# A change to a kernel

A Trainium2 kernel in Tile for eight cores. Each change is traced through the code before it is run; then its result is given, and at the end why.

## The inputs

From the reference program:

~~~python
kernel_name = 'mk_macaron_d1_jaxref_r8_d07b52'
~~~

The reference program's inputs, by name, type and shape, before any split over the cores:

~~~text
L0_attn_x: bfloat16 [4, 1024, 128]
L0_attn_w_qkv: bfloat16 [128, 384]
L0_attn_w_proj: bfloat16 [128, 128]
L0_ffn_router_w: bfloat16 [128, 14]
L0_ffn_rms_w: bfloat16 [14, 128]
L0_ffn_w1: bfloat16 [14, 128, 256]
L0_ffn_w2: bfloat16 [14, 256, 128]
L0_ffn_rms_w_s: bfloat16 [2, 128]
L0_ffn_w1_s: bfloat16 [2, 128, 256]
L0_ffn_w2_s: bfloat16 [2, 256, 128]
~~~

## The kernel

This version passes the check below. Parts that the changes do not touch are left out, as marked.

~~~python
import math
import ml_dtypes
import numpy as np
import concourse.bass as bass
from concourse import mybir
from concourse.libnrt import PhysicalAddress, get_dma_mask_from_physical, logical_to_physical_core_id
F32 = mybir.dt.float32
BF16 = mybir.dt.bfloat16
U32 = mybir.dt.uint32
ACT = mybir.ActivationFunctionType
ALU = mybir.AluOpType
AX = mybir.AxisListType
EPS = 1e-5
RMS_EPS = 1.1920929e-07
GATE_EPS = 1e-9
NODE = 128
CHIP = 8
H, DH = 16, 8
FAR = -1024.0
EXP_RANGE = 82.0
SHIFT = -3.0
SCALE = DH ** -0.5
def input_shard_spec():
    return {"L0_attn_x": (("core_a", "core_b"), None, None)}
def _bf(a):
    return np.asarray(a, np.float32).astype(ml_dtypes.bfloat16)
def _split3(v):
    v = np.asarray(v, np.float64)
    hi = _bf(v).astype(np.float64)
    mid = _bf(v - hi).astype(np.float64)
    lo = _bf(v - hi - mid).astype(np.float64)
    return hi, mid, lo
def _tables():
    plain = np.array([2.0 ** (-0.5 * (i + 1)) for i in range(H)])
    hi, mid, lo = _split3(plain / SCALE)
# ... lines 36 to 42 left out
    for par in range(2):
# ... lines 44 to 63 left out
    for g in range(4):
        for r in range(4):
            h = 4 * g + r
            for j in range(2):
                sc[32 * r + 8 + 3 * j, g] = hi[h]
                sc[32 * r + 9 + 3 * j, g] = mid[h]
                sc[32 * r + 10 + 3 * j, g] = lo[h]
            sc[32 * r + 14, 4 + g] = -hi[h]
            sc[32 * r + 15, 4 + g] = SHIFT / SCALE
    kc = kc.reshape(2, 128, 1024)
    qc = qc[:, :, None, :] + sc[None, :, 0:4, None]
    lim = ((EXP_RANGE - 6.0 * plain) / (SCALE * 128 * 1.03)) ** 2
    gt = np.zeros((128, 130), np.float32)
    gt[:, 0:128] = np.kron(np.eye(16), np.ones((8, 8)))
    gt[:, 128] = np.repeat(lim ** 8, 8)
    gt[:, 129] = 1.0
    return kc, qc, mk, sc, tk, tq, gt, plain
def kernel(tc, ins, outs):
    nc = tc.nc
    x_in = ins["L0_attn_x"]
    out = outs[0]
    kc_np, qc_np, mk_np, sc_np, tk_np, tq_np, gt_np, slopes = _tables()
    kc_d = nc.inline_tensor(_bf(kc_np), name="kc_tab")
    qc_d = nc.inline_tensor(_bf(qc_np), name="qc_tab")
    mk_d = nc.inline_tensor(_bf(mk_np), name="mk_tab")
    idf_d = nc.inline_tensor(np.eye(128, dtype=np.float32), name="idf_tab")
    idb_d = nc.inline_tensor(_bf(np.eye(128)), name="idb_tab")
    sc_d = nc.inline_tensor(sc_np, name="sc_tab")
    tk_d = nc.inline_tensor(tk_np, name="tk_tab")
    tq_d = nc.inline_tensor(tq_np, name="tq_tab")
    gt_d = nc.inline_tensor(gt_np, name="gt_tab")
    misc_np = np.zeros((128, 24), np.float32)
    misc_np[:, 0:14] = np.arange(14)[None, :]
    misc_np[:, 16:20] = -0.5
    misc_d = nc.inline_tensor(misc_np, name="misc_tab")
    par = nc.sync.partition_id() % 2
    with (
        tc.sbuf_pool(name="const", bufs=1) as cp,
        tc.sbuf_pool(name="big", bufs=1) as bp,
        tc.sbuf_pool(name="work", bufs=2) as wp,
        tc.sbuf_pool(name="abuf", bufs=14) as ap_,
# ... lines 105 to 107 left out
    ):
        class Bank:
            def __init__(self, tag, offset, bufs):
                self.kw = dict(tag=tag, offset=offset, bufs=bufs)
            def tile(self, shape, dtype, name):
                return ps.tile(shape, dtype, name=name, **self.kw)
        pz = Bank("z", 0, 2)
        pS = Bank("S", 0, 3)
        pSa = [Bank("S%d" % i, 4096 * i, 1) for i in range(3)]
        pye = Bank("ye", 8192, 2)
        pacc = Bank("acc", 12288, 1)
        pm = Bank("m", 14336, 1)
        tl = cp.tile([128, 8], F32, name="tl")
        nc.vector.memset(tl[:], 0.0)
        nc.scalar.activation(tl[:], tl[:], ACT.Silu)
        warm = cp.tile([128, 512], BF16, name="warm")
        nc.vector.memset(warm[:], 0.0)
        vaug = bp.tile([128, 8, 16, 32], BF16, name="vaug")
        nc.gpsimd.memset(vaug[:], 1.0)
        obuf = bp.tile([128, 4, 4, 2, 128], BF16, name="obuf")
        nc.vector.memset(obuf[:], 0.0)
        xt = bp.tile([128, 4, 128], BF16, name="xt")
        xv = x_in[0].rearrange("(t p two) d -> two p t d", two=2, p=128)
        nc.sync.dma_start(xt[:], xv[bass.ds(par, 1)].squeeze(0))
        rms_b = cp.tile([16, 128], BF16, name="rms_b")
        nc.scalar.dma_start(rms_b[0:2, :], ins["L0_ffn_rms_w_s"][:])
        nc.scalar.dma_start(rms_b[2:16, :], ins["L0_ffn_rms_w"][:])
        idb = cp.tile([128, 128], BF16, name="idb")
        nc.scalar.dma_start(idb[:], idb_d[:])
        misc = cp.tile([128, 24], F32, name="misc")
        nc.sync.dma_start(misc[:], misc_d[:])
        w1 = bp.tile([128, 16, 256], BF16, name="w1")
        w2 = bp.tile([128, 16, 2, 128], BF16, name="w2")
        nc.scalar.dma_start(w1[:, 0:2], ins["L0_ffn_w1_s"][:].rearrange("e d f -> d e f"))
        nc.sync.dma_start(w1[:, 2:6], ins["L0_ffn_w1"][0:4].rearrange("e d f -> d e f"))
        idf = cp.tile([128, 128], F32, name="idf")
        nc.scalar.dma_start(idf[:], idf_d[:])
        rw_b = cp.tile([128, 14], BF16, name="rw_b")
        nc.scalar.dma_start(rw_b[:], ins["L0_ffn_router_w"][:])
        for a, b in ((4, 10), (10, 14)):
            nc.sync.dma_start(w1[:, 2 + a:2 + b], ins["L0_ffn_w1"][a:b].rearrange("e d f -> d e f"))
        nc.scalar.dma_start(w2[:, 0:2], ins["L0_ffn_w2_s"][:].rearrange("e (p c) d -> p e c d", c=2))
        for a, b in ((0, 4), (4, 10), (10, 14)):
            nc.sync.dma_start(w2[:, 2 + a:2 + b], ins["L0_ffn_w2"][a:b].rearrange("e (p c) d -> p e c d", c=2))
        wqkv = bp.tile([128, 3, 4, 4, 8], BF16, name="wqkv")
        nc.sync.dma_start(wqkv[:], ins["L0_attn_w_qkv"][:].rearrange("d (t g r k) -> d t g r k", t=3, g=4, r=4))
        qc = bp.tile([128, 4, 512], BF16, name="qc")
        nc.sync.dma_start(qc[:], qc_d[:][bass.ds(par, 1)].squeeze(0))
        kc = bp.tile([128, 2, 512], BF16, name="kc")
        nc.sync.dma_start(kc[:], kc_d[:].rearrange("two p (s n) -> two p s n", s=2)[bass.ds(par, 1)].squeeze(0))
        sc = cp.tile([128, 8], F32, name="sc")
        nc.sync.dma_start(sc[:], sc_d[:])
        gtab = cp.tile([128, 130], F32, name="gtab")
        nc.sync.dma_start(gtab[:], gt_d[:])
        mk = cp.tile([128, 64], BF16, name="mk")
        nc.sync.dma_start(mk[:], mk_d[:][bass.ds(par, 1)].squeeze(0))
        wpj = bp.tile([128, 128], BF16, name="wpj")
        nc.sync.dma_start(wpj[:], ins["L0_attn_w_proj"][:])
        def warmup(n):
            for _ in range(n):
                wz = pz.tile([128, 2, 512], F32, name="wz")
                nc.tensor.matmul(wz[:, 0], warm[:, 0:128], warm[:], start=True, stop=True)
        rmsT = cp.tile([128, 16], F32, name="rmsT")
        w1s = bp.tile([128, 16, 256], BF16, name="w1s")
        wqa = bp.tile([128, 2, 4, 4, 32], BF16, name="wqa")
        hown = bp.tile([128, 2, 256], BF16, name="hown")
        hpeer = bp.tile([128, 2, 256], BF16, name="hpeer")
        kaug = bp.tile([128, 4, 2, 512], BF16, name="kaug")
        qaug = bp.tile([128, 4, 512], BF16, name="qaug")
        x1 = bp.tile([128, 4, 128], F32, name="x1")
        x2 = bp.tile([128, 4, 128], F32, name="x2")
        def prep_w1(e, eng):
            eng.tensor_scalar(w1s[:, e], w1[:, e], rmsT[:, e:e + 1], None, ALU.mult)
        def ln_stats(src, n):
            mv = wp.tile([128, n, 2], F32, name="mv%d" % n)
            st = wp.tile([128, n, 6], F32, name="st%d" % n)
            for t in range(n):
                nc.vector.bn_stats(st[:, t], src[:, t])
            for t in range(n):
                nc.vector.bn_aggr(mv[:, t], st[:, t])
            return mv
        class Pre:
            pass
        def g_norm(p, src, n):
            mv = ln_stats(src, n)
            ab = wp.tile([128, 2, n], F32, name="ab%d" % n)
            nc.vector.tensor_scalar(ab[:, 1], mv[:, :, 1], 1.0 + RMS_EPS, RMS_EPS * EPS, ALU.mult, ALU.add)
            pw = wp.tile([128, 2, n], F32, name="pw%d" % n)
            nc.gpsimd.tensor_tensor(pw[:, 1], ab[:, 1], misc[:, 16:16 + n], ALU.pow)
            nc.vector.tensor_scalar(ab[:, 0], mv[:, :, 1], EPS, None, ALU.add)
            nc.gpsimd.tensor_tensor(pw[:, 0], ab[:, 0], misc[:, 16:16 + n], ALU.pow)
            yield
            xs = wp.tile([128, n, 128], F32, name="xs%d" % n)
            for t in range(n):
                nc.vector.tensor_scalar(xs[:, t], src[:, t], mv[:, t, 0:1], pw[:, 1, t:t + 1], ALU.subtract, ALU.mult)
            yield
            tp = pm.tile([128, n, 128], F32, name="tp%d" % n)
            for t in range(n):
                nc.tensor.transpose(tp[:, t], xs[:, t], idf[:])
                if n == 4:
                    warmup(1)
            if n == 4:
                warmup(2)
            h16 = wp.tile([128, 128 * n], BF16, name="h16_%d" % n)
            p.h16 = [h16[:, 256 * i:256 * i + 256] for i in range(n // 2)]
            tpf = tp[:].rearrange("p t n -> p (t n)")
            for i in range(n // 2):
                nc.vector.tensor_copy(p.h16[i], tpf[:, 256 * i:256 * i + 256])
            p.n = n
            p.hi = h16
            p.lo = wp.tile([128, 128 * n], BF16, name="lo%d" % n)
            nc.vector.tensor_tensor(p.lo[:], tpf, h16[:], ALU.subtract)
            p.ir = wp.tile([128, n], F32, name="ir%d" % n)
            nc.vector.tensor_tensor(p.ir[:], pw[:, 0], ab[:, 1], ALU.mult)
            nc.vector.tensor_tensor(p.ir[:], p.ir[:], pw[:, 1], ALU.mult)
        def g_gates(p):
            n = p.n
            W = lambda shape, dt, name: wp.tile(shape, dt, name="%s_%d" % (name, n))
            lp = pm.tile([128, n, 14], F32, name="lp%d" % n)
            for t in range(n):
                nc.tensor.matmul(lp[:, t], p.hi[:, 128 * t:128 * t + 128], rw_b[:], start=True, stop=False)
                nc.tensor.matmul(lp[:, t], p.lo[:, 128 * t:128 * t + 128], rw_b[:], start=False, stop=True)
            lg = W([128, n, 14], F32, "lg")
            nc.vector.tensor_tensor(lg[:], lp[:], p.ir[:].unsqueeze(2).to_broadcast([128, n, 14]), ALU.mult)
            m8 = W([128, n, 8], F32, "m8")
            i8 = W([128, n, 8], U32, "i8")
            for t in range(n):
                nc.vector.max(m8[:, t], lg[:, t])
            ee = W([128, n, 2, 14], F32, "ee")
            d = W([128, n, 14], F32, "d")
            nc.vector.tensor_tensor(d[:], lg[:], m8[:, :, 0:1].to_broadcast([128, n, 14]), ALU.subtract)
            for t in range(n):
                nc.vector.max_index(i8[:, t], m8[:, t], lg[:, t])
            yield
            th = W([128, n, 14], F32, "th")
            nc.scalar.activation(th[:], d[:], ACT.Tanh, scale=0.5)
            idx = W([128, n, 2], F32, "idx")
            nc.vector.tensor_copy(idx[:], i8[:, :, 0:2])
            io = misc[:, 0:14].unsqueeze(1).to_broadcast([128, n, 14])
            o1 = W([128, n, 14], F32, "o1")
            o2 = W([128, n, 14], F32, "o2")
            nc.vector.tensor_tensor(o1[:], io, idx[:, :, 0:1].to_broadcast([128, n, 14]), ALU.is_equal)
            nc.vector.tensor_tensor(o2[:], io, idx[:, :, 1:2].to_broadcast([128, n, 14]), ALU.is_equal)
            yield
            nc.vector.tensor_scalar(th[:], th[:], -1.0, 1.0, ALU.mult, ALU.add)
            nc.vector.tensor_tensor(o1[:], o1[:], o2[:], ALU.add)
            rc = W([128, n, 14], F32, "rc")
            nc.vector.reciprocal(rc[:], th[:])
            nc.vector.tensor_scalar(ee[:, :, 0], rc[:], 2.0, -1.0, ALU.mult, ALU.add)
            nc.vector.tensor_tensor(ee[:, :, 1], ee[:, :, 0], o1[:], ALU.mult)
            yield
            sm = W([128, n, 2], F32, "sm")
            nc.vector.tensor_reduce(sm[:], ee[:], AX.X, ALU.add)
            dn = W([128, n], F32, "dn")
            nc.vector.scalar_tensor_tensor(dn[:], sm[:, :, 0], GATE_EPS, sm[:, :, 1], ALU.mult, ALU.add)
            nc.vector.reciprocal(dn[:], dn[:])
            p.gt = W([128, n, 16], F32, "gt")
            nc.vector.memset(p.gt[:, :, 0:2], 0.5)
            nc.vector.scalar_tensor_tensor(p.gt[:, :, 2:16], ee[:, :, 1], 0.5, dn[:].unsqueeze(2).to_broadcast([128, n, 14]), ALU.mult, ALU.mult)
        def run(*gens):
            for g in gens:
                for _ in g:
                    pass
        def u_z(k, h16):
            z = pz.tile([128, 2, 2, 256], F32, name="z")
            for e in range(2):
                for c in range(2):
                    nc.tensor.matmul(z[:, e, c], w1s[:, 2 * k + e, c::2], h16, start=True, stop=True)
            a = ap_.tile([128, 2, 2, 256], BF16, name="a")
            nc.scalar.activation(a[:], z[:], ACT.Silu)
            return a
        def u_ye(k, a):
            ye = pye.tile([128, 2, 2, 128], F32, name="ye")
            for t in range(2):
                for e in range(2):
                    for c in range(2):
                        nc.tensor.matmul(
                            ye[:, t, e], a[:, e, c, 128 * t:128 * t + 128], w2[:, 2 * k + e, c],
                            start=(t == 0 and e == 0 and c == 0), stop=(c == 1), skip_group_check=True,
                        )
            return ye
        class Ffn:
            def __init__(self, s, y, xin, dst, pooled):
                self.s, self.y, self.xin, self.dst, self.pooled = s, y, xin, dst, pooled
                self.late = []
                self.first = s == 0
                self.c = xin if not pooled else None
                self.acc = None
            def prod(self, k, ye, gt):
                gv = gt[:, :, 2 * k:2 * k + 2].unsqueeze(3).to_broadcast([128, 2, 2, 128])
                if k in self.pooled:
                    pr = gp_.tile([128, 2, 2, 128], F32, name="prf")
                    nc.vector.tensor_tensor(pr[:], ye[:], gv, ALU.mult)
                    if self.acc is None:
                        self.acc = pr
                    else:
                        nc.gpsimd.tensor_tensor(self.acc[:], self.acc[:], pr[:], ALU.add)
                    if k == self.pooled[-1]:
                        self.c = wp.tile([128, 2, 128], F32, name="cpool")
                        nc.gpsimd.tensor_tensor(self.c[:], self.acc[:, :, 0], self.xin, ALU.add)
                        nc.gpsimd.tensor_tensor(self.c[:], self.c[:], self.acc[:, :, 1], ALU.add)
                else:
                    pr = gp_.tile([128, 2, 2, 128], BF16, name="prb")
                    nc.vector.tensor_tensor(pr[:], ye[:], gv, ALU.mult)
                    self.late.append((k, pr))
            def accum(self):
                for k, pr in self.late:
                    for e in range(2):
                        nc.tensor.matmul(self.y, idb[:], pr[:, :, e], start=self.first, stop=True, skip_group_check=True)
                        self.first = False
                self.late = []
            def fold(self):
                self.accum()
                nc.vector.tensor_tensor(self.dst, self.y, self.c if not self.pooled else self.c[:], ALU.add)
        def g_attn_h(s):
            mv = ln_stats(x1[:, 2 * s:2 * s + 2], 2)
            va = wp.tile([128, 2], F32, name="va")
            nc.vector.tensor_scalar(va[:], mv[:, :, 1], EPS, None, ALU.add)
            rs = wp.tile([128, 2], F32, name="rs")
            nc.gpsimd.tensor_tensor(rs[:], va[:], misc[:, 16:18], ALU.pow)
            yield
            hn = wp.tile([128, 2, 128], BF16, name="hn")
            for t in range(2):
                nc.vector.tensor_scalar(hn[:, t], x1[:, 2 * s + t], mv[:, t, 0:1], rs[:, t:t + 1], ALU.subtract, ALU.mult)
            yield
            tp = pm.tile([128, 256], BF16, name="tpb")
            for t in range(2):
                nc.tensor.transpose(tp[:, 128 * t:128 * t + 128], hn[:, t], idb[:])
            nc.vector.tensor_copy(hown[:, s], tp[:])
        def phys(logical):
            return logical_to_physical_core_id(logical, 0, trn_type="TRN2")
        def engines(src, dst, n, skip=0):
            free = get_dma_mask_from_physical(src, dst)
            got = [e for e in range(16) if free >> e & 1][skip:skip + n]
            assert len(got) == n, (src, dst, free)
            return sum(1 << e for e in got)
        def send_peer(cc, s):
            for arm in tc.SwitchCoreId([mybir.EngineType.Pool], n=NODE):
                me = arm.pa.phys
                base = arm.logical - arm.logical % CHIP
                peer = phys(base + ((arm.logical % CHIP) ^ 1))
                pa = PhysicalAddress.from_phys(peer)
                cc.remote_dma(
                    hpeer[:, s], hown[:, s], remote_sem=cc.sems[s], pid=pa.pnc, routing_id=pa.rid,
                    dma_engine_mask=engines(me, peer, 8),
                )
            cc.wait_inc(cc.sems[s], 8, acquire=[hpeer[:, s]])
        def send_root(cc, s, fin):
            for arm in tc.SwitchCoreId([mybir.EngineType.Pool], n=NODE):
                me = arm.pa.phys
                rank = arm.logical % CHIP
                root = phys(arm.logical - rank)
                pa = PhysicalAddress.from_phys(root)
                for t in range(2):
                    cc.remote_dma(
                        obuf[:, 2 * s + t, rank // 2, rank % 2], fin[:, t], remote_sem=cc.sems[2 + s], pid=pa.pnc, routing_id=pa.rid,
                        dma_engine_mask=engines(me, root, 4, 4 * t),
                    )
                if rank == 0:
                    cc.wait_inc(cc.sems[2 + s], 64, acquire=[obuf[:, 2 * s:2 * s + 2]])
        def ho(s):
            return hown[:, s].rearrange("p (a n) -> p a n", a=4)
        def hp(s):
            return hpeer[:, s].rearrange("p (a n) -> p a n", a=4)
        def do_q(s, g):
            qp = pm.tile([128, 256], F32, name="qp")
            nc.tensor.matmul(qp[:], wqa[:, 0, g].rearrange("d r k -> d (r k)"), hown[:, s], start=True, stop=True)
            nc.vector.tensor_tensor(qaug[:, g, 256 * s:256 * s + 256], qp[:], qc[:, g, 256 * s:256 * s + 256], ALU.add)
        def put_k(kp, s, g, last):
            wk = wqa[:, 1, g].rearrange("d r k -> d (r k)")
            nc.tensor.matmul(kp[:, :, 0], wk, ho(s), start=True, stop=last, skip_group_check=True)
            nc.tensor.matmul(kp[:, :, 1], wk, hp(s), start=False, stop=last, skip_group_check=True)
        def do_k(s, g):
            kp = pm.tile([128, 4, 2, 64], F32, name="kp")
            put_k(kp[:], s, g, True)
            nc.vector.scalar_tensor_tensor(
                kaug[:, g, s], kp[:].rearrange("p a b n -> p (a b n)"), sc[:, 4 + g:5 + g], kc[:, s], ALU.add, ALU.add)
        def do_v(s):
            wv = wqkv[:, 2].rearrange("d g r k -> d (g r k)")
            vp = pm.tile([128, 4, 16, 8], F32, name="vp")
            for i, hx in enumerate((ho(s), hp(s))):
                for b in range(4):
                    nc.tensor.matmul(vp[64 * i:64 * i + 64, b].rearrange("p h k -> p (h k)"), hx[:, b], wv, start=True, stop=True, tile_position=(0, 64 * i))
            nc.vector.tensor_copy(vaug[:, 4 * s:4 * s + 4, :, 0:8].rearrange("p b h k -> p (b h) k"), vp[:].rearrange("p b h k -> p (b h) k"))
        def s_units(s, gs):
            b = 4 * s
            units = []
            for g in gs:
                if s:
                    units.append((512, [(g, 0, 0, 256, 0), (g, 1, 0, 256, 256)], False))
                    units.append((512, [(g, 2, 0, 256, 0), (g, 3, 0, 256, 256)], False))
                units.append((512, [
                    (g, b, 0, 64, 192), (g, b + 1, 64, 64, 128), (g, b + 2, 128, 64, 64), (g, b + 3, 192, 64, 0),
                    (g, b, 64, 192, 256), (g, b + 2, 192, 64, 448)], True))
            units.append((256, [(gs[0], b + 1, 128, 128, 0), (gs[1], b + 1, 128, 128, 128)], False))
            return units
        def pv_pieces(pieces, masked):
            if not masked:
                return pieces
            g, kb, q0, w, o = pieces[0]
            return [(g, kb, 0, 256, o)] + pieces[1:4] + pieces[5:]
        def attention(done):
# ... lines 410 to 418 left out
            def pv(item):
                s, gs, n, tot, (wid, pieces, masked), P = item
                if (s, gs[0]) not in accs:
                    pair = pacc.tile([128, 2, 256], F32, name="acc")
# ... lines 423 to 432 left out
                if n == tot - 1:
                    for g in gs:
                        ab = wp.tile([128, 256], BF16, name="accs%d" % g)
                        nc.vector.tensor_copy(ab[:], accs[(s, g)])
                        done[(s, g)] = ab
            for i, (s, gs, n, tot, u) in enumerate(units):
                wid, pieces, masked = u
                S = []
                for j in range(2):
                    S.append(pSa[j if i < 3 else (2 * i + j + 2) % 3].tile([128, 2, 512], F32, name="S"))
# ... lines 443 to 452 left out
                P = [pp_.tile([128, 2, 512], BF16, name="P") for _ in range(2)]
# ... lines 454 to 464 left out
        def g_out(s, done):
            tp = pm.tile([128, 2, 16, 32], BF16, name="otp")
            for t in range(2):
                for g in range(4):
                    nc.tensor.transpose(tp[:, t, 4 * g:4 * g + 4].rearrange("p r k -> p (r k)"), done[(s, g)][:, 128 * t:128 * t + 128], idb[:])
            rec = wp.tile([128, 2, 16, 1], F32, name="rec")
            nc.vector.reciprocal(rec[:], tp[:, :, :, 8:9])
            o_ = wp.tile([128, 2, 16, 8], BF16, name="o_")
            nc.vector.tensor_tensor(o_[:], tp[:, :, :, 0:8], rec[:].to_broadcast([128, 2, 16, 8]), ALU.mult)
            os_ = [o_[:, 0], o_[:, 1]]
            yield
            tq = pm.tile([128, 2, 128], BF16, name="tq")
            for t in range(2):
                nc.tensor.transpose(tq[:, t], os_[t].rearrange("p h k -> p (h k)"), idb[:])
            oT = wp.tile([128, 2, 128], BF16, name="oT")
            nc.vector.tensor_copy(oT[:], tq[:])
            yield
            pp = pm.tile([128, 2, 128], F32, name="pp")
            for t in range(2):
                nc.tensor.matmul(pp[:, t], oT[:, t], wpj[:], start=True, stop=True)
            nc.vector.tensor_tensor(x2[:, 2 * s:2 * s + 2], pp[:], x1[:, 2 * s:2 * s + 2], ALU.add)
            yield
        flag = cp.tile([1, 1], mybir.dt.int32, name="flag")
        def g_guard():
# ... lines 489 to 492 left out
            pg = pm.tile([128, 3, 128], F32, name="pg")
            for j, w in enumerate((wq, wk, wv)):
                nc.tensor.matmul(pg[:, j], w, w, start=True, stop=True)
            gb = wp.tile([128, 3, 128], BF16, name="gb")
            nc.vector.tensor_tensor(gb[:], pg[:], blk.unsqueeze(1).to_broadcast([128, 3, 128]), ALU.mult)
            yield
            top = wp.tile([128, 1], F32, name="top")
            nc.vector.tensor_reduce(top[:], gb[:].rearrange("p a b -> p (a b)"), AX.X, ALU.max, apply_absolute_value=True)
            cur = None
            for lvl in range(3):
                pa = pm.tile([128, 2, 128], F32, name="pa")
# ... lines 504 to 509 left out
                cur = wp.tile([128, 2, 128], BF16 if lvl < 2 else F32, name="gp%d" % lvl)
                nc.scalar.copy(cur[:], pa[:])
                yield
            pr = wp.tile([128, 128], F32, name="gpr")
            nc.vector.tensor_tensor(pr[:], cur[:, 0], cur[:, 1], ALU.mult)
            rs_ = wp.tile([128, 1], F32, name="grs")
            nc.vector.tensor_reduce(rs_[:], pr[:], AX.X, ALU.add)
            yield
            ph = pm.tile([128, 1], F32, name="ph")
            nc.tensor.matmul(ph[:], blk, rs_[:], start=True, stop=True)
            b1 = wp.tile([128, 1], F32, name="gb1")
            nc.vector.tensor_scalar(b1[:], ph[:], gtab[:, 128:129], None, ALU.is_gt)
            bad = wp.tile([128, 1], F32, name="gbad")
            nc.vector.scalar_tensor_tensor(bad[:], top[:], 16.0, b1[:], ALU.is_ge, ALU.add)
            yield
            pf = pm.tile([1, 1], F32, name="pf")
            nc.tensor.matmul(pf[:], bad[:], gtab[:, 129:130], start=True, stop=True)
            nc.vector.tensor_copy(flag[:], pf[:])
        def slow_attention():
            tkb = bp.tile([128, 1024], F32, name="tkb")
            nc.sync.dma_start(tkb[:], tk_d[:][bass.ds(par, 1)].squeeze(0).partition_broadcast(128))
            tqb = bp.tile([128, 4], F32, name="tqb")
            nc.sync.dma_start(tqb[:], tq_d[:][bass.ds(par, 1)].squeeze(0))
            far = bp.tile([128, 4, 1024], BF16, name="far")
# ... lines 534 to 537 left out
            osl = bp.tile([128, 4, 16, 8], BF16, name="osl")
            for g in range(4):
                qf = bp.tile([128, 512], F32, name="qf")
                kf = bp.tile([128, 2, 512], F32, name="kf")
                for s in range(2):
                    qp = pm.tile([128, 256], F32, name="qp")
                    nc.tensor.matmul(qp[:], wqa[:, 0, g].rearrange("d r k -> d (r k)"), hown[:, s], start=True, stop=True)
                    nc.vector.tensor_copy(qf[:, 256 * s:256 * s + 256], qp[:])
                    kp = pm.tile([128, 4, 2, 64], F32, name="kp")
                    put_k(kp[:], s, g, True)
                    nc.vector.tensor_copy(kf[:, s], kp[:].rearrange("p a b n -> p (a b n)"))
                for r in range(4):
                    h = 4 * g + r
                    for t in range(4):
                        nk = 256 * (t + 1)
                        S = pS.tile([128, 2, 512], F32, name="S")
# ... lines 554 to 558 left out
                        fb = wp.tile([128, 1024], F32, name="fb")
# ... lines 560 to 562 left out
                        nm = wp.tile([128, 1], F32, name="nm")
                        nc.vector.tensor_reduce(nm[:], fb[:, 0:nk], AX.X, ALU.max, negate=True)
                        pf_ = wp.tile([128, 1024], BF16, name="pfb")
                        nc.scalar.activation(pf_[:, 0:nk], fb[:, 0:nk], ACT.Exp, bias=nm[:])
                        acc = pacc.tile([128, 32], F32, name="acc")
                        for kb in range(2 * t + 2):
                            pt = pm.tile([128, 128], BF16, name="pt")
                            nc.tensor.transpose(pt[:], pf_[:, 128 * kb:128 * kb + 128], idb[:])
                            pts = wp.tile([128, 128], BF16, name="pts")
                            nc.vector.tensor_copy(pts[:], pt[:])
                            nc.tensor.matmul(acc[:], pts[:], vaug[:, kb, h], start=(kb == 0), stop=(kb == 2 * t + 1))
                        rc_ = wp.tile([128, 1], F32, name="rcs")
                        nc.vector.reciprocal(rc_[:], acc[:, 8:9])
                        nc.vector.tensor_scalar(osl[:, t, h], acc[:, 0:8], rc_[:], None, ALU.mult)
            for t in range(4):
                tq_ = pm.tile([128, 128], BF16, name="tq")
                nc.tensor.transpose(tq_[:], osl[:, t].rearrange("p h k -> p (h k)"), idb[:])
                oT = wp.tile([128, 128], BF16, name="oTs")
                nc.vector.tensor_copy(oT[:], tq_[:])
                pp = pm.tile([128, 128], F32, name="pp")
                nc.tensor.matmul(pp[:], oT[:], wpj[:], start=True, stop=True)
                nc.vector.tensor_tensor(x2[:, t], pp[:], x1[:, t], ALU.add)
        def chain(*gens):
            for g in gens:
                yield from g
        ov = out[:].rearrange("b (t p q) d -> p t b (q d)", t=4, q=2)
        ENG = {mybir.EngineType.Activation, mybir.EngineType.PE, mybir.EngineType.DVE, mybir.EngineType.Pool}
        with tc.collective(
            replica_groups=[list(range(8))], shared_outs=[hpeer[:], obuf[:]], sems=4,
        ) as cc:
            p = Pre()
            seq = [(s, k) for s in range(2) for k in range(8)]
            with tc.manual_schedule(engines=ENG):
                warmup(8)
                rmp = pm.tile([128, 16], BF16, name="rmp")
                nc.tensor.transpose(rmp[:], rms_b[:], idb[0:16, 0:16])
                warmup(5)
                nc.vector.tensor_copy(rmsT[:], rmp[:])
                for e in range(4):
                    nc.scalar.activation(w1s[:, e], w1[:, e], ACT.Copy, scale=rmsT[:, e:e + 1])
                nn = g_norm(p, xt, 4)
                next(nn)
                warmup(6)
                prep_w1(4, nc.vector)
                prep_w1(5, nc.vector)
                run(nn)
                a = []
                def z_next():
                    s, k = seq[len(a)]
                    a.append(u_z(k, p.h16[s]))
                z_next()
                gg = g_gates(p)
                next(gg)
                z_next()
                prep_w1(6, nc.vector)
                prep_w1(7, nc.vector)
                for e in range(8, 16):
                    prep_w1(e, nc.gpsimd)
                nc.gpsimd.memset(wqa[:], 0.0)
                for t in range(2):
                    nc.gpsimd.tensor_copy(wqa[:, t, :, :, 0:8], wqkv[:, t])
                z_next()
                run(gg)
                for _ in range(4):
                    z_next()
                ye = {}
                yt = pacc.tile([128, 2, 2, 128], F32, name="y")
                F = [Ffn(s, yt[:, s], xt[:, 2 * s:2 * s + 2], x1[:, 2 * s:2 * s + 2], (1, 2, 3)) for s in range(2)]
                def do_ye(n):
                    ye[n] = u_ye(seq[n][1], a[n])
                LATE = (6, 7)
                upto = (8, 9, 9, 10, 10, 11, 11, 12, 13, 14, 15, 16)
                def step(n):
                    if n + 1 < 8 + LATE[0] and n + 1 not in ye:
                        do_ye(n + 1)
                    s, k = seq[n]
                    F[s].accum()
                    F[s].prod(k, ye[n], p.gt[:, 2 * s:2 * s + 2])
                    while len(a) < (upto[n] if n < 12 else 16):
                        z_next()
                        if len(a) == 16:
                            nc.scalar.activation(tl[:], a[15][:, 0, 0, 0:8], ACT.Exp)
                    if 2 <= n <= 7 or n in (11, 12):
                        next(guard, None)
                do_ye(0)
                guard = g_guard()
# ... lines 649 to 651 left out
                hA = g_attn_h(0)
                next(hA)
                step(9)
                next(hA)
                step(10)
                run(hA)
            send_peer(cc, 0)
            with tc.manual_schedule(engines=ENG):
                step(11)
                do_q(0, 0)
                step(12)
                run(guard)
                do_q(0, 1)
                step(13)
                do_k(0, 0)
                F[1].fold()
            fin = [wp.tile([128, 2, 128], BF16, name="fin") for _ in range(2)]
            def ffn2(P2, a2, f):
                ys = []
                def f_z():
                    s, k = seq[len(a2)]
                    a2.append(u_z(k, P2[s].h16[0]))
                yt2 = pacc.tile([128, 2, 2, 128], F32, name="y")
                F2 = [Ffn(s, yt2[:, s], x2[:, 2 * s:2 * s + 2], fin[s][:], (1, 2, 3)) for s in range(2)]
                def f_ye(n):
                    ys.append((n, u_ye(seq[n][1], a2[n])))
                def f_prod():
                    n, ye_ = ys.pop(0)
                    s, k = seq[n]
                    F2[s].accum()
                    F2[s].prod(k, ye_, P2[s].gt)
                    if k == 7:
                        F2[s].fold()
                for n in range(16):
                    next(f, None)
                    if n + 2 == 8:
                        for _ in range(3):
                            next(f, None)
                    while len(a2) < min(16, n + 3):
                        f_z()
                    f_ye(n)
                    if len(ys) > 1:
                        f_prod()
                f_prod()
            def late_ffn():
                y = pacc.tile([128, 2, 128], F32, name="yl")
                G = Ffn(0, y[:], x1[:, 2:4], x1[:, 2:4], ())
                for k in LATE:
                    ye_ = u_ye(k, a[8 + k])
                    G.accum()
                    G.prod(k, ye_, p.gt[:, 2:4])
                    yield
                G.fold()
            def fast():
                p0, p1 = Pre(), Pre()
                done = {}
                a2 = []
                att = attention(done)
                with tc.manual_schedule(engines=ENG):
                    L = late_ffn()
                    for i in att:
                        if i == 0:
                            do_k(0, 1)
                            do_q(0, 2)
                            next(L)
                        elif i == 2:
                            do_k(0, 2)
                            next(L)
                        elif i == 3:
                            do_v(0)
                        elif i == 4:
                            do_q(0, 3)
                            run(L)
                        elif i == 5:
                            hB = g_attn_h(1)
                            next(hB)
                        elif i == 6:
                            do_k(0, 3)
                            next(hB)
                        elif i == 7:
                            run(hB)
                            break
                send_peer(cc, 1)
                with tc.manual_schedule(engines=ENG):
                    f = None
                    for i in att:
                        if i in QH:
                            do_q(1, QH.index(i))
                        elif i == VH:
                            do_v(1)
                        elif i in KH:
                            do_k(1, KH.index(i))
                        if i == 18:
                            f = chain(g_out(0, done), g_norm(p0, x2[:, 0:2], 2), g_gates(p0))
                        elif i < 0:
                            if not a2:
                                nc.scalar.activation(tl[:], tl[:], ACT.Silu)
                            run(f)
                            s, k = seq[len(a2)]
                            a2.append(u_z(k, p0.h16[0]))
                        if f:
                            next(f, None)
                    f = chain(g_out(1, done), g_norm(p1, x2[:, 2:4], 2), g_gates(p1))
                    ffn2((p0, p1), a2, f)
            def slow():
                L = late_ffn()
                run(L)
                run(g_attn_h(1))
                send_peer(cc, 1)
                slow_attention()
                p0, p1 = Pre(), Pre()
                run(g_norm(p0, x2[:, 0:2], 2), g_gates(p0))
                run(g_norm(p1, x2[:, 2:4], 2), g_gates(p1))
                ffn2((p0, p1), [], iter(()))
            QH = (8, 10, 22, 24)
            VH = 14
            KH = (12, 16, 26, 28)
            unsafe = nc.values_load(flag[0:1, 0:1], min_val=0, max_val=256)
            with tc.If(unsafe == 0, preferred_fallthrough_block=True) as arms:
                fast()
            with arms.Else():
                slow()
            for s in range(2):
                send_root(cc, s, fin[s])
                for t in range(2 * s, 2 * s + 2):
                    nc.sync.dma_start(ov[:, t], obuf[:, t].rearrange("p b q d -> p b (q d)"))
~~~

## The check

Each version is built for the chip and then run in the instruction-level simulator with its race detector on. The run must end, and the outputs must be finite and agree with the reference within bounds. A version can fail by a data race, a semaphore race, a deadlock, NaN or inf, wrong values, a read of memory that it has not written, or a refusal by the build. The simulator fills memory that was never written with NaN and refuses most reads of bytes that still belong to an earlier tile. Tile gives a tile its slot at its first write; tiles of one tag take their slots in the order in which the code first writes them, while other ready work may be reordered; a deadlock over slots is found when the kernel is built.

## Change 1, to the kernel above

~~~diff
--- before.py
+++ after.py
@@ -94,9 +94,8 @@
     gt_d = nc.inline_tensor(gt_np, name="gt_tab")
     misc_np = np.zeros((128, 24), np.float32)
     misc_np[:, 0:14] = np.arange(14)[None, :]
-    misc_np[:, 16:20] = -0.5
     misc_d = nc.inline_tensor(misc_np, name="misc_tab")
-    par = nc.sync.partition_id() % 2
+    parv = nc.vector.partition_id() % 2
     with (
         tc.sbuf_pool(name="const", bufs=1) as cp,
         tc.sbuf_pool(name="big", bufs=1) as bp,
@@ -117,38 +116,41 @@
         pye = Bank("ye", 8192, 2)
         pacc = Bank("acc", 12288, 1)
         pm = Bank("m", 14336, 1)
+        xall = bp.tile([128, 4, 2, 128], BF16, name="xall")
+        nc.sync.dma_start(xall[:], x_in[0].rearrange("(t p two) d -> p t two d", two=2, p=128))
+        rms_b = cp.tile([16, 128], BF16, name="rms_b")
+        nc.scalar.dma_start(rms_b[0:2, :], ins["L0_ffn_rms_w_s"][:])
+        w1 = bp.tile([128, 16, 256], BF16, name="w1")
+        w2 = bp.tile([128, 16, 2, 128], BF16, name="w2")
+        nc.sync.dma_start(w1[:, 0:2], ins["L0_ffn_w1_s"][:].rearrange("e d f -> d e f"))
+        nc.scalar.dma_start(rms_b[2:16, :], ins["L0_ffn_rms_w"][:])
+        idb = cp.tile([128, 128], BF16, name="idb")
+        nc.scalar.dma_start(idb[:], idb_d[:])
+        nc.sync.dma_start(w1[:, 2:6], ins["L0_ffn_w1"][0:4].rearrange("e d f -> d e f"))
+        idf = cp.tile([128, 128], F32, name="idf")
+        nc.scalar.dma_start(idf[:], idf_d[:])
+        rw_b = cp.tile([128, 14], BF16, name="rw_b")
+        nc.scalar.dma_start(rw_b[:], ins["L0_ffn_router_w"][:])
+        misc = cp.tile([128, 24], F32, name="misc")
+        nc.scalar.dma_start(misc[:], misc_d[:])
         tl = cp.tile([128, 8], F32, name="tl")
         nc.vector.memset(tl[:], 0.0)
         nc.scalar.activation(tl[:], tl[:], ACT.Silu)
         warm = cp.tile([128, 512], BF16, name="warm")
         nc.vector.memset(warm[:], 0.0)
+        half = cp.tile([128, 2], F32, name="half")
+        nc.gpsimd.memset(half[:], -0.5)
         vaug = bp.tile([128, 8, 16, 32], BF16, name="vaug")
         nc.gpsimd.memset(vaug[:], 1.0)
         obuf = bp.tile([128, 4, 4, 2, 128], BF16, name="obuf")
         nc.vector.memset(obuf[:], 0.0)
         xt = bp.tile([128, 4, 128], BF16, name="xt")
-        xv = x_in[0].rearrange("(t p two) d -> two p t d", two=2, p=128)
-        nc.sync.dma_start(xt[:], xv[bass.ds(par, 1)].squeeze(0))
-        rms_b = cp.tile([16, 128], BF16, name="rms_b")
-        nc.scalar.dma_start(rms_b[0:2, :], ins["L0_ffn_rms_w_s"][:])
-        nc.scalar.dma_start(rms_b[2:16, :], ins["L0_ffn_rms_w"][:])
-        idb = cp.tile([128, 128], BF16, name="idb")
-        nc.scalar.dma_start(idb[:], idb_d[:])
-        misc = cp.tile([128, 24], F32, name="misc")
-        nc.sync.dma_start(misc[:], misc_d[:])
-        w1 = bp.tile([128, 16, 256], BF16, name="w1")
-        w2 = bp.tile([128, 16, 2, 128], BF16, name="w2")
-        nc.scalar.dma_start(w1[:, 0:2], ins["L0_ffn_w1_s"][:].rearrange("e d f -> d e f"))
-        nc.sync.dma_start(w1[:, 2:6], ins["L0_ffn_w1"][0:4].rearrange("e d f -> d e f"))
-        idf = cp.tile([128, 128], F32, name="idf")
-        nc.scalar.dma_start(idf[:], idf_d[:])
-        rw_b = cp.tile([128, 14], BF16, name="rw_b")
-        nc.scalar.dma_start(rw_b[:], ins["L0_ffn_router_w"][:])
         for a, b in ((4, 10), (10, 14)):
             nc.sync.dma_start(w1[:, 2 + a:2 + b], ins["L0_ffn_w1"][a:b].rearrange("e d f -> d e f"))
         nc.scalar.dma_start(w2[:, 0:2], ins["L0_ffn_w2_s"][:].rearrange("e (p c) d -> p e c d", c=2))
         for a, b in ((0, 4), (4, 10), (10, 14)):
             nc.sync.dma_start(w2[:, 2 + a:2 + b], ins["L0_ffn_w2"][a:b].rearrange("e (p c) d -> p e c d", c=2))
+        par = nc.sync.partition_id() % 2
         wqkv = bp.tile([128, 3, 4, 4, 8], BF16, name="wqkv")
         nc.sync.dma_start(wqkv[:], ins["L0_attn_w_qkv"][:].rearrange("d (t g r k) -> d t g r k", t=3, g=4, r=4))
         qc = bp.tile([128, 4, 512], BF16, name="qc")
@@ -193,9 +195,9 @@
             ab = wp.tile([128, 2, n], F32, name="ab%d" % n)
             nc.vector.tensor_scalar(ab[:, 1], mv[:, :, 1], 1.0 + RMS_EPS, RMS_EPS * EPS, ALU.mult, ALU.add)
             pw = wp.tile([128, 2, n], F32, name="pw%d" % n)
-            nc.gpsimd.tensor_tensor(pw[:, 1], ab[:, 1], misc[:, 16:16 + n], ALU.pow)
+            nc.gpsimd.tensor_tensor(pw[:, 1], ab[:, 1], half[:, 0:n], ALU.pow)
             nc.vector.tensor_scalar(ab[:, 0], mv[:, :, 1], EPS, None, ALU.add)
-            nc.gpsimd.tensor_tensor(pw[:, 0], ab[:, 0], misc[:, 16:16 + n], ALU.pow)
+            nc.gpsimd.tensor_tensor(pw[:, 0], ab[:, 0], half[:, 0:n], ALU.pow)
             yield
             xs = wp.tile([128, n, 128], F32, name="xs%d" % n)
             for t in range(n):
@@ -204,15 +206,11 @@
             tp = pm.tile([128, n, 128], F32, name="tp%d" % n)
             for t in range(n):
                 nc.tensor.transpose(tp[:, t], xs[:, t], idf[:])
-                if n == 4:
-                    warmup(1)
-            if n == 4:
-                warmup(2)
-            h16 = wp.tile([128, 128 * n], BF16, name="h16_%d" % n)
-            p.h16 = [h16[:, 256 * i:256 * i + 256] for i in range(n // 2)]
+            h16 = wp.tile([128, 128 * n], BF16, name="h16")
+            p.h16 = h16[:]
             tpf = tp[:].rearrange("p t n -> p (t n)")
-            for i in range(n // 2):
-                nc.vector.tensor_copy(p.h16[i], tpf[:, 256 * i:256 * i + 256])
+            nc.vector.tensor_copy(h16[:], tpf)
+            yield
             p.n = n
             p.hi = h16
             p.lo = wp.tile([128, 128 * n], BF16, name="lo%d" % n)
@@ -324,7 +322,7 @@
             va = wp.tile([128, 2], F32, name="va")
             nc.vector.tensor_scalar(va[:], mv[:, :, 1], EPS, None, ALU.add)
             rs = wp.tile([128, 2], F32, name="rs")
-            nc.gpsimd.tensor_tensor(rs[:], va[:], misc[:, 16:18], ALU.pow)
+            nc.gpsimd.tensor_tensor(rs[:], va[:], half[:], ALU.pow)
             yield
             hn = wp.tile([128, 2, 128], BF16, name="hn")
             for t in range(2):
@@ -352,19 +350,20 @@
                     dma_engine_mask=engines(me, peer, 8),
                 )
             cc.wait_inc(cc.sems[s], 8, acquire=[hpeer[:, s]])
-        def send_root(cc, s, fin):
+        def send_root(cc, sem, ts, fin):
             for arm in tc.SwitchCoreId([mybir.EngineType.Pool], n=NODE):
                 me = arm.pa.phys
                 rank = arm.logical % CHIP
                 root = phys(arm.logical - rank)
                 pa = PhysicalAddress.from_phys(root)
-                for t in range(2):
+                ne = 8 // len(ts)
+                for i, t in enumerate(ts):
                     cc.remote_dma(
-                        obuf[:, 2 * s + t, rank // 2, rank % 2], fin[:, t], remote_sem=cc.sems[2 + s], pid=pa.pnc, routing_id=pa.rid,
-                        dma_engine_mask=engines(me, root, 4, 4 * t),
+                        obuf[:, t, rank // 2, rank % 2], fin[:, t % 2], remote_sem=sem, pid=pa.pnc, routing_id=pa.rid,
+                        dma_engine_mask=engines(me, root, ne, ne * i),
                     )
                 if rank == 0:
-                    cc.wait_inc(cc.sems[2 + s], 64, acquire=[obuf[:, 2 * s:2 * s + 2]])
+                    cc.wait_inc(sem, 64, acquire=[obuf[:, ts[0]:ts[-1] + 1]])
         def ho(s):
             return hown[:, s].rearrange("p (a n) -> p a n", a=4)
         def hp(s):
@@ -588,11 +587,12 @@
         ov = out[:].rearrange("b (t p q) d -> p t b (q d)", t=4, q=2)
         ENG = {mybir.EngineType.Activation, mybir.EngineType.PE, mybir.EngineType.DVE, mybir.EngineType.Pool}
         with tc.collective(
-            replica_groups=[list(range(8))], shared_outs=[hpeer[:], obuf[:]], sems=4,
+            replica_groups=[list(range(8))], shared_outs=[hpeer[:], obuf[:]], sems=5,
         ) as cc:
-            p = Pre()
+            P1 = Pre(), Pre()
             seq = [(s, k) for s in range(2) for k in range(8)]
             with tc.manual_schedule(engines=ENG):
+                nc.vector.tensor_copy(xt[:], xall[:, :, bass.ds(parv, 1)].squeeze(2))
                 warmup(8)
                 rmp = pm.tile([128, 16], BF16, name="rmp")
                 nc.tensor.transpose(rmp[:], rms_b[:], idb[0:16, 0:16])
@@ -600,20 +600,26 @@
                 nc.vector.tensor_copy(rmsT[:], rmp[:])
                 for e in range(4):
                     nc.scalar.activation(w1s[:, e], w1[:, e], ACT.Copy, scale=rmsT[:, e:e + 1])
-                nn = g_norm(p, xt, 4)
-                next(nn)
-                warmup(6)
-                prep_w1(4, nc.vector)
-                prep_w1(5, nc.vector)
-                run(nn)
                 a = []
                 def z_next():
                     s, k = seq[len(a)]
-                    a.append(u_z(k, p.h16[s]))
+                    a.append(u_z(k, P1[s].h16))
+                nA, nB = (g_norm(P1[s], xt[:, 2 * s:2 * s + 2], 2) for s in range(2))
+                gA, gB = (g_gates(P1[s]) for s in range(2))
+                next(nA)
+                warmup(3)
+                next(nA)
+                next(nB)
+                next(nA)
                 z_next()
-                gg = g_gates(p)
-                next(gg)
+                run(nA)
+                next(gA)
+                next(nB)
+                prep_w1(4, nc.vector)
+                prep_w1(5, nc.vector)
                 z_next()
+                next(gA)
+                next(nB)
                 prep_w1(6, nc.vector)
                 prep_w1(7, nc.vector)
                 for e in range(8, 16):
@@ -622,9 +628,17 @@
                 for t in range(2):
                     nc.gpsimd.tensor_copy(wqa[:, t, :, :, 0:8], wqkv[:, t])
                 z_next()
-                run(gg)
-                for _ in range(4):
-                    z_next()
+                next(gA)
+                run(nB)
+                z_next()
+                run(gA)
+                next(gB)
+                z_next()
+                next(gB)
+                z_next()
+                next(gB)
+                z_next()
+                run(gB)
                 ye = {}
                 yt = pacc.tile([128, 2, 2, 128], F32, name="y")
                 F = [Ffn(s, yt[:, s], xt[:, 2 * s:2 * s + 2], x1[:, 2 * s:2 * s + 2], (1, 2, 3)) for s in range(2)]
@@ -637,7 +651,7 @@
                         do_ye(n + 1)
                     s, k = seq[n]
                     F[s].accum()
-                    F[s].prod(k, ye[n], p.gt[:, 2 * s:2 * s + 2])
+                    F[s].prod(k, ye[n], P1[s].gt)
                     while len(a) < (upto[n] if n < 12 else 16):
                         z_next()
                         if len(a) == 16:
@@ -670,7 +684,7 @@
                 ys = []
                 def f_z():
                     s, k = seq[len(a2)]
-                    a2.append(u_z(k, P2[s].h16[0]))
+                    a2.append(u_z(k, P2[s].h16))
                 yt2 = pacc.tile([128, 2, 2, 128], F32, name="y")
                 F2 = [Ffn(s, yt2[:, s], x2[:, 2 * s:2 * s + 2], fin[s][:], (1, 2, 3)) for s in range(2)]
                 def f_ye(n):
@@ -682,24 +696,37 @@
                     F2[s].prod(k, ye_, P2[s].gt)
                     if k == 7:
                         F2[s].fold()
-                for n in range(16):
+                for n in range(15):
                     next(f, None)
-                    if n + 2 == 8:
-                        for _ in range(3):
-                            next(f, None)
                     while len(a2) < min(16, n + 3):
                         f_z()
                     f_ye(n)
                     if len(ys) > 1:
                         f_prod()
                 f_prod()
+                yl = []
+                for i in range(2):
+                    y = pye.tile([128, 2, 128], F32, name="yel")
+                    for e in range(2):
+                        for c in range(2):
+                            nc.tensor.matmul(
+                                y[:, e], a2[15][:, e, c, 128 * i:128 * i + 128], w2[:, 14 + e, c],
+                                start=(e == 0 and c == 0), stop=(c == 1), skip_group_check=True)
+                    yl.append(y)
+                F2[1].accum()
+                cf = wp.tile([128, 2, 128], F32, name="cf")
+                nc.vector.tensor_tensor(cf[:], yt2[:, 1], F2[1].c[:], ALU.add)
+                for i in range(2):
+                    for e in range(2):
+                        nc.vector.scalar_tensor_tensor(
+                            fin[1][:, i] if e else cf[:, i], yl[i][:, e], P2[1].gt[:, i, 14 + e:15 + e], cf[:, i], ALU.mult, ALU.add)
             def late_ffn():
                 y = pacc.tile([128, 2, 128], F32, name="yl")
                 G = Ffn(0, y[:], x1[:, 2:4], x1[:, 2:4], ())
                 for k in LATE:
                     ye_ = u_ye(k, a[8 + k])
                     G.accum()
-                    G.prod(k, ye_, p.gt[:, 2:4])
+                    G.prod(k, ye_, P1[1].gt)
                     yield
                 G.fold()
             def fast():
@@ -748,7 +775,7 @@
                                 nc.scalar.activation(tl[:], tl[:], ACT.Silu)
                             run(f)
                             s, k = seq[len(a2)]
-                            a2.append(u_z(k, p0.h16[0]))
+                            a2.append(u_z(k, p0.h16))
                         if f:
                             next(f, None)
                     f = chain(g_out(1, done), g_norm(p1, x2[:, 2:4], 2), g_gates(p1))
@@ -771,7 +798,7 @@
                 fast()
             with arms.Else():
                 slow()
-            for s in range(2):
-                send_root(cc, s, fin[s])
-                for t in range(2 * s, 2 * s + 2):
-                    nc.sync.dma_start(ov[:, t], obuf[:, t].rearrange("p b q d -> p b (q d)"))
+            for i, ts in enumerate(((0, 1), (2,), (3,))):
+                send_root(cc, cc.sems[2 + i], ts, fin[ts[0] // 2])
+                for t in ts:
+                    (nc.scalar if t == 3 else nc.sync).dma_start(ov[:, t], obuf[:, t].rearrange("p b q d -> p b (q d)"))
~~~

### Trace

**1. The hunks, in order.**
- misc loses columns 16:20. `par` moves down, and `parv = nc.vector.partition_id() % 2` is new.
- Loads are reordered. `xall` [128,4,2,128] BF16 and `half` [128,2] F32 are new, and `xt` loses its DMA.
- g_norm reads `half`; the warmups go; `h16` becomes one tag; there is a new `yield` after the copy into `h16`, before `lo`.
- g_attn_h reads `half`.
- send_root takes a semaphore and a tuple of t; sems goes 4 to 5.
- `P1` is a pair of Pre, with `xt` copied from `xall`. nA, nB, gA, gB are interleaved, and gates come from `P1[s].gt`.
- ffn2 runs n to 14, its three extra `next(f)` calls are gone, and a tail adds `yel` tiles (tag "ye") and `cf`.
- Output goes in three sends.

**2. xall, xt, half, misc.** `xall` is written whole by one DMA with t p two d matching p t two d. The DVE copy `xt[:] <- xall[:, :, bass.ds(parv, 1)].squeeze(2)` has shape [128,4,128] on both sides, and the index register belongs to the same engine, vector. It stands ahead of every reader of `xt`. `half` is memset over both columns; all printed g_norm calls now have n = 2, so `half[:, 0:n]` is in range. The printed reads of misc that remain use columns 0:14. Closed.

**3. Moved loads.** `par` is defined before its first use at `qc`. `rms_b`, `idb`, `idf`, `rw_b` and `w1` are each still written once under the same name, before the first reader. SBUF: the removed n = 4 tags (xs4 alone 2 x 2048 B) exceed `xall` 2048 + `cf` 2048 + 8. Closed.

**4. Prologue interleaving.** The order is nA#1 (pw), nA#2 (xs), nB#1, nA#3 (tp, h16), z(0), run(nA) (lo, ir), gA#1 (lp), nB#2, z(1), gA#2, nB#3 (tp, h16), z(2), gA#3, run(nB), z(3), run(gA), gB#1 and so on. The count of z is 7, as before.

Does bank m (`pm = Bank("m", 14336, 1)`, one slot) stay free of overlap? Between nA#3 and run(nA) only u_z runs, on pz. Between nB#3 and run(nB) there are gA#2, z(2) and gA#3, and none takes a pm tile. gB#1 takes lp after `lo` of B. p.n is set before gA#1. Closed for the prologue.

The two-slot work tags (h16, gt_2, pw2, ab2) serve A and B. p0 and p1 reuse them later, after the last readers: late_ffn reads `P1[1].gt` by i == 4. Closed.

**5. send_root.** For ts = (0,1), ne = 4, so two transfers x 4 engines x 8 senders = 64. For (2,) and (3,), ne = 8 and 8 x 8 = 64. The wait is 64 on each of sems 2, 3, 4, and sems=5 covers them. `fin[:, t % 2]` gives 0,1 of fin[0], then 0 and 1 of fin[1]. `ts[0] // 2` gives 0, 1, 1. Closed.

**6. ffn2 order.** `f` has 3 + 3 + 3 yields. Call #6 falls at n = 5 and sets p1.h16. The first z of s = 1 is index 8, needed at n = 6. Call #10, at n = 9, sets p1.gt, and ye 8 is multiplied in that same trip after the call. In the loop, bank m sees only `f` itself; f_z, f_ye and f_prod use pz, pye and pacc. Closed.

**7. ffn2 tail.** Trip 14 issues ye 14 and multiplies 13; the last f_prod multiplies 14 (s = 1, k = 6). The two `yel` tiles take the two ye slots, both already read. In `yel`, e = 0, c = 0 starts and clears the bank's bits; e = 1, c = 0 overwrites because its bits are clear, as the Trainium skill's PSUM page states. `F2[1].accum()` adds k = 6. `cf` is y + c, then gates 14 and 15 with w2 rows 14 and 15. The fused DVE op has one PSUM tensor input, and the [128,1] scalar is in SBUF. fin[1] is fully written. Closed.

**8. The new yield inside fast().** After the change g_norm writes `tp = pm.tile(...)`, copies it to h16, yields, and only on the next call runs `nc.vector.tensor_tensor(p.lo[:], tpf, h16[:], ALU.subtract)`, the last reader of tp. Does anything take bank m across that yield?

In fast(), `f` is made at i == 18, and `if f: next(f, None)` runs once per yielded i, after the do_q/do_k branch:
- i = 18: #1, g_out otp, rec, o_.
- i = 19: #2, tq, oT.
- i = 20: #3, pp, x2.
- i = 21: #4, stats and pw.
- i = 22: do_q(1, 2) first, then #5, xs.
- i = 23: #6, tp and h16; stops with tp still to be read.
- i = 24: `if i in QH: do_q(1, QH.index(i))` with QH = (8, 10, 22, 24), so do_q(1, 3) comes first and takes `qp = pm.tile([128, 256], F32, name="qp")`. Only afterwards does #7 issue `lo`.

**9. Are the values of i consecutive?** The yields of attention are left out. Printed consumers use 0, 2, 3, 4, 5, 6, 7, so odd values occur. With pairs of groups, s_units gives 3 units for s = 0 and 7 for s = 1, 20 in all, while KH reaches 28; this fits two yields per unit. A skipped value between 19 and 23 would move tp to 24, after do_q, and avoid the overlap. Nothing printed suggests such a skip.

**10. Does the overlap hang?** The slot of tag "m" is single, so the PE matmul writing qp needs tp released, which needs `lo` on DVE. The block is `tc.manual_schedule(engines=ENG)` with PE and DVE in it, so DVE keeps written order: the qaug add of do_q, which reads qp, stands ahead of `lo`. The skill's PSUM page also gives VectorE a strict FIFO queue. The add waits for the qp matmul, the matmul waits for `lo`, and `lo` is behind the add. That is a cycle. Before the change, tp to `ir` sat in one stage with no yield, so no pm tile crossed one.

**11. Weighing.** Prologue, sends, ffn2 order and tail close. The cycle over the one slot of bank m at i = 23/24 is a matter of written order, independent of timing, and should be met at build, ahead of any simulated value. The remaining doubt is the left-out yield pattern. Forecast: a deadlock over the slot of tag "m".

Verdict before the run: it deadlocks (chance of passing: 10 in 100).

### Result

The version deadlocked.

~~~text
concourse.bass_interp.DeadlockException: Deadlock detected!
Tile qp_1591 (needed by I-1592, InstMatmult from kernel.py::373) is waiting for a slot of tag 'm' of pool 'ps' (bufs=1); all of that tag's slots are held by tp2_1564.
If the tiles on a line above must be live at the same time, raise bufs= for their tag or give some of them another tag.
If tiles on the same bytes must be live at the same time, give one of them other bytes, for example with offset= or a larger ring window.
Core 0, ins I-1593, InstTensorTensor from kernel.py::374 deadlocked waiting for instruction I-1592, InstMatmult from kernel.py::373 to complete in instruction I-1593
Core 0, ins I-1595, InstTensorTensor from kernel.py::217 deadlocked waiting for instruction I-1593, InstTensorTensor from kernel.py::374 to start in instruction I-1595
Core 0, ins I-1597, InstTensorTensor from kernel.py::219 deadlocked waiting for instruction I-1595, InstTensorTensor from kernel.py::217 to start in instruction I-1597
Core 0, ins I-1598, InstTensorTensor from kernel.py::220 deadlocked waiting for instruction I-1597, InstTensorTensor from kernel.py::219 to complete in instruction I-1598
Core 0, ins I-1600, InstMatmult from kernel.py::226 deadlocked waiting for instruction I-1592, InstMatmult from kernel.py::373 to start in instruction I-1600
Core 0, ins I-1601, InstMatmult from kernel.py::227 deadlocked waiting for instruction I-1595, InstTensorTensor from kernel.py::217 to complete in instruction I-1601
Core 0, ins I-1601, InstMatmult from kernel.py::227 deadlocked waiting for instruction I-1600, InstMatmult from kernel.py::226 to start in instruction I-1601
Core 0, ins I-1601, InstMatmult from kernel.py::227 deadlocked waiting for instruction I-1592, InstMatmult from kernel.py::373 to start in instruction I-1601
Core 0, ins I-1602, InstMatmult from kernel.py::226 deadlocked waiting for instruction I-1601, InstMatmult from kernel.py::227 to start in instruction I-1602
[cut]
~~~

## Trying a fix

Steps 8 to 10 found it: `qp_1591` is the tile of `do_q(1, 3)`, `tp2_1564` holds tag 'm', and I-1595 (`lo`) stands behind I-1593 (the `qaug` add). The repair must put no `pm` tile between `tp` and `lo`; moving that `do_q` to 23 keeps the new yield.

~~~diff
--- before.py
+++ after.py
@@ -791,5 +791,5 @@
                 run(g_norm(p1, x2[:, 2:4], 2), g_gates(p1))
                 ffn2((p0, p1), [], iter(()))
-            QH = (8, 10, 22, 24)
+            QH = (8, 10, 22, 23)
             VH = 14
             KH = (12, 16, 26, 28)
~~~

At 23 `do_q(1, 3)` takes and frees bank m before call 6 of `f` writes `tp`; at 24 only `f` uses it, and `lo`, `ir`, `lp` follow. The `do_k` calls at 26 and 28 find no open tile. The message implies that 18 to 23 are all yielded, so 23 is likely hit. `hown[:, 1]` is ready long before. The remaining risk is a second fault hidden by this one, in the dynamic `xall` copy, the tail or the sends. Chance of passing: 83 in 100.

The patched version passed the check.

The run confirms the cause and that trip 23 is yielded, since without it the second half of `qaug` for g = 3 would stay unwritten; it was not run on a chip. The patch cures the fault and gives up only the later place of one `do_q`. `g_norm` still leaves `tp` open across its yield, so the cure rests on trip numbers. "must put no `pm` tile" is too strong: a `qaug` add written after `lo` would also break the cycle.

## Why change 1 failed

The deciding rule is that, under a manual schedule, the last reader of a tile of a one-slot tag must not stand, in its own engine's order, behind an instruction that waits for the next tile of that tag, directly or through another engine. It comes from the slot count of `pm`, the written order and the message.

On a chip. The build stops while the instructions are being ordered, so no program exists and nothing reaches a chip.

The trace in hindsight. The forecast of a deadlock was right. Steps 8 and 10 decided it: they found the slot, the subtract and the `qaug` add that the message names.

Step 1 is false where it says "misc loses columns 16:20". The array keeps 24 columns; only the -0.5 fill goes.

Step 3 is false where it says that each load's tile is "still written once". `rms_b` is filled by two DMAs and `w1` by four, each of its own slice; no slice is written twice, so the conclusion holds.

Step 4 is false where it says "Between nB#3 and run(nB) there are gA#2, z(2) and gA#3". gA#2 precedes nB#3, as that step's own order says; of those, only z(2) and gA#3 lie between. Its conclusion holds.

Step 9 rested on left-out lines of `attention`, and its two yields per unit stays a guess. The message prints no value of i, but a `qp` tile that meets an open `tp` fits only `do_q(1, 3)` at 24, after six calls of `f` in trips 18 to 23. The patched version passes with that `do_q` at 23, which agrees.

To carry over. When a new yield splits a generator stage under a manual schedule, check that each tile of a one-slot tag has its last reader before the yield, or list which tiles of that tag the caller's loop writes before it resumes the generator, and whether their users stand ahead of that last reader on its engine.
